# A change to a kernel

A Trainium2 kernel in raw Bass. Each change is traced through the code before it is run; then its result is given, and at the end why.

## The inputs

From the reference program:

~~~python
kernel_name = 'mk_xattn_ffn_d1_seqx_r8_d2ed59'
~~~

The reference program's inputs, by name, type and shape:

~~~text
x: float32 [8, 128, 256]
ctx_2048: float32 [8, 128, 256]
L0_xattn_Wq: float32 [256, 256]
L0_xattn_Wk: float32 [64, 256]
L0_xattn_Wv: float32 [64, 256]
L0_xattn_Wfc: float32 [256, 256]
L0_xattn_bfc: float32 [256]
L0_ffn_Wr: float32 [64, 256]
L0_ffn_router_bias: float32 [64]
L0_ffn_affinity: float32 [64, 4]
L0_ffn_te_W1: float32 [128, 256]
L0_ffn_te_b1: float32 [128]
L0_ffn_te_W2: float32 [4, 128]
L0_ffn_te_b2: float32 [4]
L0_ffn_Wg: float32 [64, 256, 64]
L0_ffn_Wu: float32 [64, 256, 64]
L0_ffn_Wd: float32 [64, 64, 256]
L0_ffn_Sg: float32 [2, 256, 256]
L0_ffn_Su: float32 [2, 256, 256]
L0_ffn_Sd: float32 [2, 256, 256]
~~~

## The kernel

This version passes the check below. Parts that the changes do not touch are left out, as marked.

~~~python
from contextlib import ExitStack
import concourse.bass as bass
from concourse import mybir
F32 = mybir.dt.float32
F32R = mybir.dt.float32r
I32 = mybir.dt.int32
ACT = mybir.ActivationFunctionType
ALU = mybir.AluOpType
AX_X = mybir.AxisListType.X
P = 128
B, T, D = 8, 128, 256
NC = D // P
HEADS, GROUPS = 32, 8
J = HEADS // GROUPS
HD = D // HEADS
STRIP = 32
SG = P // STRIP
NG = GROUPS // SG
E, F = 64, 64
TOPK = 4
H_SHARED = 256
N_SHARED = 2
ND = 4
TOK = B * T
HALF = TOK // 2
SHARED_UNITS = N_SHARED * H_SHARED // P
EXPERT_UNITS = E * F // P
UNITS = SHARED_UNITS + EXPERT_UNITS
SHARED_STEPS = 2 * SHARED_UNITS
EARLY = 3
EPS = 1e-5
SCALE = float(HD) ** -0.5
GUARD = 1e-8
FAR = 3.0e38
TOP = ("logits with bias", "eight largest", "four largest and fillers")
STRIKE = ("four largest struck out", "chosen")
COMBINE = ("sum of exp", "exp of the chosen", "their sum", "guarded sum", "one over it", "combine weights")
BY_EXPERT = ("combine weights by expert",)
GATE = ("domain logits", "their maximum", "domain logits less their maximum", "one over the domains' sum",
# ... lines 40 to 43 left out
LN_STEPS = 7
def gate_step(name):
    return GATE.index(name) + 1
def build(nc, x, ctx, Wq, Wk, Wv, Wfc, bfc, Wr, rbias, aff, W1, b1, W2, b2, Wg, Wu, Wd, Sg, Su, Sd,
          ident_d, onesel_d, jmask_d, out):
    c_dram = nc.dram_tensor("combine_scratch", (E, TOK), F32, kind="Internal").ap()
    with ExitStack() as stack:
        def sb(name, shape, dt=F32):
            return stack.enter_context(nc.sbuf_tensor(name, shape, dt))
        def sem(name):
            return stack.enter_context(nc.semaphore(name))
        bank = [stack.enter_context(nc.psum_tensor(f"bank{i}", [P, 512], F32)) for i in range(8)]
# ... lines 56 to 58 left out
        ACC = [bank[2:4], bank[4:6]]
# ... lines 60 to 149 left out
        NW = ["ident", "wq", "wkv", "onesel", "jmask", "wfc", "wr", "w1", "w2", "aff", "bfc", "b1", "b2", "rbias"]
# ... lines 151 to 163 left out
        a_w, a_xcT, a_qkv, a_V, a_kT, a_qT, a_exp, a_O, a_attnT, a_x2hi = (
            sem(f"a_{n}") for n in ("w", "xcT", "qkv", "V", "kT", "qT", "exp", "O", "attnT", "x2hi"))
        a_lg, a_h1, a_td, a_ex, a_sil, a_hhi, a_whi, a_yT = (sem(f"a_{n}") for n in ("lg", "h1", "td", "ex", "sil", "hhi", "whi", "yT"))
        (v_w, v_const, v_stats, v_xn, v_lo, v_qT, v_max, v_mhi, v_ml, v_D, v_rec, v_norm, v_x2, v_x2n, v_x2lo, v_ident) = (
            sem(f"v_{n}") for n in ("w", "const", "stats", "xn", "lo", "qT", "max", "mhi", "ml", "D", "rec", "norm",
                                    "x2", "x2n", "x2lo", "ident"))
        v_gate, v_su, v_h, v_hlo, v_yT, v_y = (sem(f"v_{n}") for n in ("gate", "su", "h", "hlo", "yT", "y"))
        g_const, g_zero, g_xb, g_ln, g_gate, g_wlo = (sem(f"g_{n}") for n in ("const", "zero", "xb", "ln", "gate", "wlo"))
        FIRST_N, LAST_N = -2, B + 1
        LOOP = (2, 6)
        def iterations(eng, body):
            def has(k):
                return 0 <= k < B
            for n in range(FIRST_N, LOOP[0]):
                body(n, n % 2, has)
            with eng.Fori(LOOP[0] // 2, LOOP[1] // 2) as t:
                n = 2 * t
                body(n, 0, lambda k: True)
                body(n + 1, 1, lambda k: True)
            for n in range(LOOP[1], LAST_N + 1):
                body(n, n % 2, has)
        SPLIT_AT = {-1: (0, 1), 0: (2,), 1: (3,)}
        SCORES_AT = ((0,),(1,),(2,),(3,),(4,5),(6,),(7,),())
        def n_is(n, value):
            return isinstance(n, int) and n == value
        def wait(eng, s, value):
            if isinstance(value, int) and value <= 0:
                return
            eng.wait_ge(s, value)
        block = stack.enter_context(nc.Block())
        @block.sync
        def _(sp):
            sp.dma_start(x_all[:, 0:D], x[0]).then_inc(x_first, 16)
            sp.dma_start(ident[:], ident_d).then_inc(arrived["ident"], 16)
            sp.dma_start(ctx_in[0][:], ctx[0]).then_inc(ctx_arrived[0], 16)
            sp.dma_start(wq_n[:], Wq.rearrange("(a p) i -> p a i", p=P)).then_inc(arrived["wq"], 16)
            sp.dma_start(wkv_n[0:64, :], Wk).then_inc(arrived["wkv"], 16)
            sp.dma_start(wkv_n[64:128, :], Wv).then_inc(arrived["wkv"], 16)
            sp.dma_start(x_all[:, D:].rearrange("p (b d) -> p b d", b=B - 1),
                         x[1:B].rearrange("b p d -> p b d")).then_inc(x_rest, 16)
            sp.dma_start(ctx_in[1][:], ctx[1]).then_inc(ctx_arrived[1], 16)
            sp.dma_start(onesel_raw[:], onesel_d).then_inc(arrived["onesel"], 16)
            sp.dma_start(jmask[:], jmask_d).then_inc(arrived["jmask"], 16)
            sp.dma_start(wfc_n[:], Wfc.rearrange("(a p) i -> p a i", p=P)).then_inc(arrived["wfc"], 16)
            sp.dma_start(wr_n[:], Wr).then_inc(arrived["wr"], 16)
            sp.dma_start(w1_n[:], W1).then_inc(arrived["w1"], 16)
            sp.dma_start(w2_n[:], W2).then_inc(arrived["w2"], 16)
# ... lines 211 to 214 left out
            sp.dma_start(rbias_b[:], rbias.rearrange("(a n) -> a n", a=1).broadcast_to([P, E])).then_inc(arrived["rbias"], 16)
            def load_unit(i, gate_up, down):
                for m in range(2):
                    dst = raw[i][:, m * D:(m + 1) * D]
                    src = gate_up[m]
                    if len(src.shape) == 4:
                        sp.dma_start(dst.rearrange("p (e c f) -> p e c f", e=2, c=NC), src).then_inc(raw_in[i], 16)
                    else:
                        sp.dma_start(dst.rearrange("p (c f) -> p c f", c=NC), src).then_inc(raw_in[i], 16)
                sp.dma_start(raw[i][:, 2 * D:3 * D], down).then_inc(raw_in[i], 16)
            def shared(u):
                s, h = divmod(u, H_SHARED // P)
                cols = slice(h * P, (h + 1) * P)
                return ([w[s, :, cols].rearrange("(p c) f -> p c f", c=NC) for w in (Sg, Su)],
                        Sd[s, h * P:(h + 1) * P, :])
            def experts(u):
                e = 2 * (u - SHARED_UNITS)
                return ([w[bass.ds(e, 2)].rearrange("e (p c) f -> p e c f", c=NC) for w in (Wg, Wu)],
                        Wd.rearrange("e f d -> (e f) d")[bass.ds(e * F, P), :])
            def load_combine(i, u):
                e = 2 * (u - SHARED_UNITS)
                for k in range(2):
                    sp.dma_start(cb[i][k * F:(k + 1) * F, :],
                                 c_dram[bass.ds(e + k, 1), :].broadcast_to([F, TOK])).then_inc(cb_in[i], 16)
            for u in range(2):
                load_unit(u, *shared(u))
            def load_ctx(t):
                for i in range(2):
                    sp.wait_ge(pe_T1, 2 * t + i - 1)
                    sp.dma_start(ctx_in[i][:], ctx.rearrange("b p d -> (b p) d")[bass.ds((2 * t + i) * P, P), :])\
                      .then_inc(ctx_arrived[i], 16)
            load_ctx(1)
            for u in range(2, SHARED_UNITS):
                sp.wait_ge(g_wlo, u - 1)
                load_unit(u % 2, *shared(u))
            with sp.Fori(2, B // 2) as t:
                load_ctx(t)
            for u in range(SHARED_UNITS, SHARED_UNITS + 2):
                wait(sp, g_wlo, u - 1)
                load_unit(u % 2, *experts(u))
            for h in range(2):
# ... lines 256 to 261 left out
            load_combine(1, SHARED_UNITS + 1)
            with sp.Fori((SHARED_UNITS + 2) // 2, (UNITS) // 2) as t:
                u = 2 * t
                for i in range(2):
                    sp.wait_ge(g_wlo, u + i - 1)
                    load_unit(i, *experts(u + i))
                    sp.wait_ge(v_h, 2 * (u + i) - 2)
# ... lines 269 to 275 left out
        def _(pool):
# ... lines 277 to 291 left out
                def step(out_, a, b, op):
                    nc.gpsimd.tensor_tensor(out_, a, b, op).then_inc(g_ln, 1)
                    done[0] = done[0] + 1
                    pool.wait_ge(g_ln, done[0])
# ... lines 296 to 303 left out
            def split(i, w, u, n_raw, used, pairs):
# ... lines 305 to 310 left out
                if pairs:
                    for m in range(2):
                        s = slice(m * D, (m + 1) * D)
                        order = "p (e c f) -> p c e f"
                        nc.gpsimd.tensor_tensor(wlo[w][:, s].rearrange("p (c e f) -> p c e f", c=NC, e=2),
                                                raw[i][:, s].rearrange(order, c=NC, e=2),
                                                whi[w][:, s].bitcast(F32).rearrange("p (c e f) -> p c e f", c=NC, e=2),
                                                ALU.subtract)
                else:
                    nc.gpsimd.tensor_tensor(gu_lo, gu, gu_hi, ALU.subtract)
                pool.wait_ge(a_whi, 2 * u + 2)
                wait(pool, pe_D, used)
                nc.gpsimd.tensor_tensor(wlo[w][:, 2 * D:3 * D], raw[i][:, 2 * D:3 * D],
                                        whi[w][:, 2 * D:3 * D].bitcast(F32), ALU.subtract).then_inc(g_wlo, 1)
            def body(n, odd, has):
                if n_is(n, FIRST_N):
                    pool.wait_ge(v_stats, 1)
                    deviations(0, 1, 0)
                    pool.wait_ge(v_stats, 2)
                    deviations(1, B, LN_STEPS)
                if has(n - 2):
                    k = n - 2
                    pool.wait_ge(v_stats, k + 3)
                    wait(pool, v_x2n, k)
                    deviations(LN2, LN2 + 1, LN_STEPS * (k + 2))
                if n_is(n, 0):
                    pool.wait_ge(x_rest, 16)
                    pool.wait_ge(arrived["bfc"], 16)
                    for b in range(B):
                        nc.gpsimd.tensor_tensor(xb_all[:, b * D:(b + 1) * D], x_all[:, b * D:(b + 1) * D], bfc_b[:],
                                                ALU.add).then_inc(g_xb, 1)
                if isinstance(n, int) and n in SPLIT_AT:
                    for u in SPLIT_AT[n]:
                        split(u % 2, u, u, 48 * (u // 2 + 1), 0, False)
            iterations(pool, body)
            pool.wait_ge(v_gate, gate_step("largest logit"))
# ... lines 347 to 349 left out
            for i in range(2):
                split(i, i, SHARED_UNITS + i, 24 * SHARED_UNITS + 48, SHARED_UNITS + i + 1, True)
            with pool.Fori((SHARED_UNITS + 2) // 2, (UNITS) // 2) as t:
                u = 2 * t
                for i in range(2):
                    split(i, i, u + i, 24 * u + 48, 2 * (u + i) - 2, True)
        @block.scalar
        def _(act):
# ... lines 358 to 360 left out
            def weights_hi(i, w, n_raw, used, pairs):
                act.wait_ge(raw_in[i], n_raw)
                wait(act, pe_U, used)
                for m in range(2):
                    s = slice(m * D, (m + 1) * D)
                    if pairs:
                        ins = nc.scalar.activation(whi[w][:, s].rearrange("p (c e f) -> p c e f", c=NC, e=2),
                                                   raw[i][:, s].rearrange("p (e c f) -> p c e f", c=NC, e=2), copy)
                    else:
                        ins = nc.scalar.activation(whi[w][:, s], raw[i][:, s], copy)
                ins.then_inc(a_whi, 1)
                wait(act, pe_D, used)
                nc.scalar.activation(whi[w][:, 2 * D:], raw[i][:, 2 * D:], copy).then_inc(a_whi, 1)
            def silu(v, i):
                act.wait_ge(pe_G, v + 1)
                wait(act, v_su, v - 1)
                nc.scalar.activation(sil[i][:], G_ps[:], ACT.Silu).then_inc(a_sil, 1)
            def hidden_hi(v, i):
                act.wait_ge(v_h, v + 1)
                wait(act, pe_D, v - 1)
                nc.scalar.activation(hhi[i][:], hh[i][:], copy).then_inc(a_hhi, 1)
            def body(n, odd, has):
# ... lines 383 to 395 left out
                for g in range(GROUPS):
                    if has(n):
                        act.wait_ge(pe_ST, 8 * n + g + 1)
                        wait(act, pe_PV, 2 * n - 1 + g // SG)
                        nc.scalar.activation(Pr[g], ST_ps[g % 2][:], exp, scale=SCALE).then_inc(a_exp, 1)
                    if isinstance(n, int) and n in SPLIT_AT and g == (4 if n < 0 else 7):
                        for u in SPLIT_AT[n]:
                            weights_hi(u % 2, u, 48 * (u // 2 + 1), 0, False)
                    if g == 2 and n_is(n, -1):
                        act.wait_ge(pe_w, 3)
                        nc.scalar.activation(wfcT[:], bank[4][:], copy).then_inc(a_w, 1)
                    if g == 0 and has(n - 1):
                        evac_O(n - 1, 1)
                    if g == 3 and (n_is(n, B) or n_is(n, B + 1)):
                        silu(n - B, (n - B) % 2)
                        hidden_hi(n - B, (n - B) % 2)
                    if g == 0 and has(n + 1):
                        k = n + 1
                        if isinstance(k, int) and k < 2:
                            act.wait_ge(g_const, 2)
                        act.wait_ge(a_qkv, k + 1)
                        nc.scalar.activation(Vw[1 - odd][:].rearrange("p (g r) -> p g r", g=GROUPS)[:, :, 0:HD],
                                             v_sb[:].rearrange("p (g d) -> p g d", g=GROUPS), copy).then_inc(a_V, 1)
                    if g == 3 and has(n + 2):
                        k = n + 2
                        act.wait_ge(pe_T1, k + 1)
                        wait(act, pe_PJ, k)
                        nc.scalar.activation(xcT[:], O_ps[0][:], copy).then_inc(a_xcT, 1)
                    if g == 4 and has(n - 2):
                        k = n - 2
                        act.wait_ge(pe_XT, k + 1)
                        nc.scalar.activation(xmT[:, :, bass.ds(k, 1)], O_ps[1][:, D:D + NC].rearrange("p (c a) -> p c a", a=1), copy)
                        nc.scalar.activation(x2hi[:, :, bass.ds(k * T, T)], O_ps[1][:, 0:D].rearrange("p (c t) -> p c t", c=NC),
                                             copy).then_inc(a_x2hi, 1)
                    if g == 4 and has(n - 1):
                        act.wait_ge(pe_AT, n)
                        wait(act, pe_FC, n - 1)
                        nc.scalar.activation(attnT[:], MB[:, 0:D], copy).then_inc(a_attnT, 1)
                    if g == 5 and has(n + 2):
                        k = n + 2
                        act.wait_ge(pe_PJ, k + 1)
                        wait(act, pe_QKT, 3 * k)
                        wait(act, a_V, k)
                        nc.scalar.activation(v_sb[:], MA[:, D + 64:D + 128], copy)
                        kv = krep[:].rearrange("p (g r d) -> p g r d", g=GROUPS, r=4)
                        nc.scalar.activation(kv[:, :, 0:2, :],
                                             MA[:, D:D + 64].rearrange("p (g a d) -> p g a d", g=GROUPS, a=1)
                                             .broadcast_to([P, GROUPS, 2, HD]), copy)
                        qv = qrep[:].rearrange("p (h r d) -> p h r d", h=HEADS, r=4)
                        nc.scalar.activation(qv[:, :, 0:4:2, :],
                                             MA[:, 0:D].rearrange("p (h a d) -> p h a d", h=HEADS, a=1)
                                             .broadcast_to([P, HEADS, 2, HD]), copy).then_inc(a_qkv, 1)
                    if g == 6 and has(n):
                        evac_O(n, 0)
            def evac_O(k, G):
                act.wait_ge(pe_PV, 2 * k + G + 1)
                wait(act, pe_OT, 2 * k - 1 + G)
                nc.scalar.activation(O_sb[G][:], O_ps[G][:], copy).then_inc(a_O, 1)
            iterations(act, body)
            silu(2, 0)
            act.wait_ge(pe_h1, 1)
            act.wait_ge(arrived["b1"], 16)
# ... lines 458 to 461 left out
            for v in range(EARLY, SHARED_STEPS):
# ... lines 463 to 473 left out
                if v == SHARED_STEPS - 2:
                    weights_hi(0, 0, 24 * SHARED_UNITS + 48, SHARED_UNITS + 1, True)
            def two_units(u, used_second):
                for i in range(2):
                    for half in range(2):
                        v = 2 * (u + i) + half
                        silu(v, half)
                        if half == 0:
                            weights_hi(1 - i, 1 - i, 24 * (u + 2 * i) + 48, 2 * (u + i) if i else used_second, True)
                        hidden_hi(v, half)
            two_units(SHARED_UNITS, SHARED_UNITS + 2)
            with act.Fori((SHARED_UNITS + 2) // 2, (UNITS - 2) // 2) as t:
                two_units(2 * t, 4 * t)
            for u in range(UNITS - 2, UNITS):
                for half in range(2):
                    silu(2 * u + half, half)
                    if half == 0 and u + 1 < UNITS:
                        weights_hi(1, 1, 24 * (UNITS - 2) + 48, 2 * u, True)
                    hidden_hi(2 * u + half, half)
            for half in range(2):
                act.wait_ge(pe_D, 2 * UNITS - 1 + half)
                nc.scalar.activation(yT[:, 0, half * HALF:(half + 1) * HALF], ACC[half][0][:], copy).then_inc(a_yT, 1)
        @block.vector
        def _(dve):
            def statistics(slot, row):
                return nc.vector.bn_stats(stats[:, slot].rearrange("p a s -> p (a s)"), row)
            def query_weights():
                dve.wait_ge(pe_w, 1)
                for cG in range(NC * NG):
                    last = nc.vector.tensor_copy(wqT[:, cG * P:(cG + 1) * P].rearrange("p (j s d) -> p j s d", j=J, s=SG),
                                                 bank[0][:, cG * P:(cG + 1) * P].rearrange("p (s j d) -> p j s d", j=J, s=SG))
                last.then_inc(v_w, 1)
            def layernorm(slot, src, dst, done):
                nc.vector.tensor_scalar(dst, src, moments[:, bass.ds(slot, 1), 0], rstd[:, bass.ds(slot, 1)],
                                        ALU.subtract, ALU.mult).then_inc(done, 1)
            def maximum(k, par, g):
                dve.wait_ge(pe_S, 8 * k + g + 1)
                nc.vector.tensor_reduce(mx[par][:, J * g:J * g + J], S_ps[g % 2][:].rearrange("p (j t) -> p j t", j=J),
                                        AX_X, ALU.max).then_inc(v_max, 1)
            def normalise(k, G):
                src = (MA, MB)[G][:].rearrange("p (j s r) -> p j s r", j=J, s=SG)
                dve.wait_ge(pe_OT, 2 * k + G + 1)
                r = rec[:, G, :].rearrange("p (j s a) -> p j s a", j=J, a=1)
                nc.vector.reciprocal(r, src[:, :, :, HD:HD + 1]).then_inc(v_rec, 1)
                dve.wait_ge(v_rec, 2 * k + G + 1)
                wait(dve, pe_AT, k)
                nc.vector.tensor_tensor(attn[:, G * P:(G + 1) * P].rearrange("p (s j d) -> p j s d", s=SG, j=J),
                                        src[:, :, :, 0:HD], r.broadcast_to([P, J, SG, HD]), ALU.mult).then_inc(v_norm, 1)
            def hidden(v, h, c=None, n_cb=None):
                dve.wait_ge(pe_U, v + 1)
                dve.wait_ge(a_sil, v + 1)
                if c is None:
                    nc.vector.tensor_tensor(hh[h][:], U_ps[:], sil[h][:], ALU.mult).then_inc(v_su, 1)
                    dve.wait_ge(v_su, v + 1)
                    nc.vector.engine_nop().then_inc(v_h, 1)
                else:
                    nc.vector.tensor_tensor(su[h][:], U_ps[:], sil[h][:], ALU.mult).then_inc(v_su, 1)
                    dve.wait_ge(v_su, v + 1)
                    dve.wait_ge(cb_first if n_is(v, SHARED_STEPS) else cb_in[c], n_cb)
                    nc.vector.tensor_tensor(hh[h][:], su[h][:], cb[c][:, h * HALF:(h + 1) * HALF],
                                            ALU.mult).then_inc(v_h, 1)
            def hidden_low(v, h):
                dve.wait_ge(a_hhi, v + 1)
                nc.vector.tensor_tensor(hlo[h][:], hh[h][:], hhi[h][:].bitcast(F32), ALU.subtract).then_inc(v_hlo, 1)
            def body(n, odd, has):
                k1 = n + 1
                if n_is(n, FIRST_N):
                    dve.wait_ge(x_first, 16)
                    statistics(0, x_all[:, 0:D]).then_inc(v_stats, 1)
# ... lines 543 to 557 left out
                if has(n + 2):
                    k = n + 2
                    dve.wait_ge(g_ln, LN_STEPS * (1 if n_is(k, 0) else 2))
                    wait(dve, pe_T1, k)
                    layernorm(k, x_all[:, bass.ds(k * D, D)], xn[:], v_xn)
# ... lines 563 to 566 left out
                for g in range(GROUPS):
                    if g in (1, 2) and has(n - 1):
                        normalise(n - 1, g - 1)
                    if g == 2 and n_is(n, FIRST_N):
                        query_weights()
                        dve.wait_ge(arrived["ident"], 16)
# ... lines 573 to 576 left out
                        last.then_inc(v_stats, 1)
                    if g == 0 and n_is(n, -1):
                        dve.wait_ge(arrived["onesel"], 16)
                        nc.vector.tensor_copy(onesel[:], onesel_raw[:]).then_inc(v_const, 1)
                    if g == 4 and n_is(n, 0):
                        dve.wait_ge(pe_w, 4)
                        nc.vector.tensor_copy(wrT[:], bank[5][:, 0:NC * E]).then_inc(v_w, 1)
# ... lines 584 to 588 left out
                        nc.vector.tensor_copy(w1T[:], bank[5][:, P:P + NC * P])
                        nc.vector.tensor_copy(w2T[:], bank[5][:, P + NC * P:P + NC * P + ND])
                        nc.vector.tensor_copy(affT[:], bank[5][0:ND, P + NC * P + 64:P + NC * P + 64 + E]).then_inc(v_w, 1)
                    if g == 1 and n_is(n, B + 1):
                        hidden(1, 1)
                    if g == 2 and n_is(n, B + 1):
                        hidden_low(1, 1)
                    if g == 3 and n_is(n, B):
                        hidden(0, 0)
                        hidden_low(0, 0)
                    if has(k1):
                        for i in SCORES_AT[g]:
                            maximum(k1, 1 - odd, i)
                    if g == 1 and has(n - 2):
                        k = n - 2
                        dve.wait_ge(g_ln, LN_STEPS * (k + 3))
                        wait(dve, pe_XT, k)
                        layernorm(LN2, xb_all[:, bass.ds(k * D, D)], x2n[:], v_x2n)
                    if g == 4 and has(n - 2):
                        k = n - 2
                        dve.wait_ge(a_x2hi, k + 1)
                        nc.vector.tensor_tensor(x2lo[:, :, bass.ds(k * T, T)], O_ps[1][:, 0:D].rearrange("p (c t) -> p c t", c=NC),
                                                x2hi[:, :, bass.ds(k * T, T)].bitcast(F32), ALU.subtract).then_inc(v_x2lo, 1)
                    if g == 5 and has(n + 2):
                        k = n + 2
                        dve.wait_ge(a_qkv, k + 1)
                        kv = krep[:].rearrange("p (g r d) -> p g r d", g=GROUPS, r=4)
                        nc.vector.tensor_tensor(kv[:, :, 2:4, :],
                                                MA[:, D:D + 64].rearrange("p (g a d) -> p g a d", g=GROUPS, a=1)
                                                .broadcast_to([P, GROUPS, 2, HD]), kv[:, :, 0:2, :].bitcast(F32), ALU.subtract)
                        qv = qrep[:].rearrange("p (h r d) -> p h r d", h=HEADS, r=4)
                        nc.vector.tensor_tensor(qv[:, :, 1:4:2, :],
                                                MA[:, 0:D].rearrange("p (h a d) -> p h a d", h=HEADS, a=1)
                                                .broadcast_to([P, HEADS, 2, HD]), qv[:, :, 0:4:2, :].bitcast(F32),
                                                ALU.subtract).then_inc(v_lo, 1)
                if has(k1):
                    dve.wait_ge(v_max, 8 * k1 + 8)
                    m = mx[1 - odd][:].rearrange("p (h a) -> p h a", a=1)
                    wait(dve, pe_MT, k1)
                    nc.vector.tensor_scalar(ml[:, 0, :, 0:1], m, -1.0, None, ALU.mult).then_inc(v_mhi, 1)
                    dve.wait_ge(v_mhi, k1 + 1)
                    nc.vector.scalar_tensor_tensor(out=ml[:, 0, :, 1:2], in0=m, scalar=-1.0, in1=ml[:, 0, :, 0:1].bitcast(F32),
                                                   op0=ALU.mult, op1=ALU.subtract).then_inc(v_ml, 1)
                if has(n - 1):
                    k = n - 1
                    dve.wait_ge(pe_FC, k + 1)
                    if isinstance(k, int) and k == 0:
# ... lines 636 to 640 left out
            def step(name, ins):
                steps.append(name)
                ins.then_inc(v_gate, 1)
                dve.wait_ge(v_gate, gate_step(name))
            def logits_sum():
                for i in range(2):
                    b = slice(i * B // 2, (i + 1) * B // 2)
                    dve.wait_ge(a_lg, i + 1)
                    last = nc.vector.tensor_tensor(lg[:, b, :], ACC[1][i][:].rearrange("p (b m e) -> p b m e", b=B // 2, m=2)[:, :, 1, :],
                                                   lg_hi[:, b, :], ALU.add)
                step("logits without the domains' share", last)
            def domains_in():
                dve.wait_ge(pe_td, 1)
                dve.wait_ge(arrived["b2"], 16)
                step("domain logits", nc.vector.tensor_tensor(td[:], MB[0:B, 0:ND], b2_b[:], ALU.add))
                step("their maximum", nc.vector.tensor_reduce(tdm[:], td[:], AX_X, ALU.max))
                step("domain logits less their maximum", nc.vector.tensor_scalar(td[:], td[:], tdm[:, 0:1], None, ALU.subtract))
            def domains_out():
                dve.wait_ge(a_td, 1)
                step("one over the domains' sum", nc.vector.reciprocal(tdr[:], tds[:]))
                step("half the domain shares", nc.vector.tensor_scalar(tdn[:], td[:], tdr[:, 0:1], 0.5, ALU.mult, ALU.mult))
            def domains_spread():
                dve.wait_ge(pe_tdT, 1)
                step("shares by domain", nc.vector.tensor_copy(tdT[:], MA[0:ND, 0:B]))
                step("shares for every token", nc.vector.tensor_copy(
                    tdb[:].rearrange("p (b t) -> p b t", b=B), tdT[:].rearrange("p (b a) -> p b a", a=1).broadcast_to([ND, B, T])))
            def logits_whole():
                dve.wait_ge(pe_dom, 1)
                dve.wait_ge(arrived["rbias"], 16)
                step("logits", nc.vector.tensor_tensor(lg[:], MB[:].rearrange("p (b e) -> p b e", b=B), lg[:], ALU.add))
                step("largest logit", nc.vector.tensor_reduce(lmax[:], lg[:], AX_X, ALU.max))
            def batches(h):
                return slice(h * B // 2, (h + 1) * B // 2)
            def over_experts(per_token):
                return per_token.rearrange("p (b a) -> p b a", a=1).broadcast_to([P, B // 2, E])
            def largest_biased(h):
                r = batches(h)
                step(("logits with bias", h), nc.vector.tensor_tensor(
                    lb[:, r, 0:E], lg[:, r], rbias_b[:].rearrange("p (a e) -> p a e", a=1).broadcast_to([P, B // 2, E]), ALU.add))
                for b in range(r.start, r.stop):
                    ins = nc.vector.max(top[:, b, :], lb[:, b, 0:E])
                step(("eight largest", h), ins)
                step(("four largest and fillers", h), nc.vector.memset(top[:, r, TOPK:8], FAR))
            def chosen(h):
                r = batches(h)
                for b in range(r.start, r.stop):
                    ins = nc.vector.match_replace(rep[:, b, :], top[:, b, :], lb[:, b, :], -FAR)
                step(("four largest struck out", h), ins)
                step(("chosen", h), nc.vector.tensor_tensor(sel[:, r], rep[:, r, 0:E], lb[:, r, 0:E], ALU.not_equal))
            def combine(h):
                r = batches(h)
                dve.wait_ge(a_ex, 1)
                step(("sum of exp", h), nc.vector.tensor_reduce(z_all[:, r], ex[:, r], AX_X, ALU.add))
                step(("exp of the chosen", h), nc.vector.tensor_tensor(ex[:, r], ex[:, r], sel[:, r], ALU.mult))
                step(("their sum", h), nc.vector.tensor_reduce(z_top[:, r], ex[:, r], AX_X, ALU.add))
                step(("guarded sum", h), nc.vector.scalar_tensor_tensor(out=z_all[:, r], in0=z_all[:, r], scalar=GUARD,
                                                                        in1=z_top[:, r], op0=ALU.mult, op1=ALU.add))
                step(("one over it", h), nc.vector.reciprocal(z_top[:, r], z_all[:, r]))
                step(("combine weights", h), nc.vector.tensor_tensor(cw[:, r], ex[:, r], over_experts(z_top[:, r]), ALU.mult))
            def combine_by_expert(h):
                dve.wait_ge(pe_cT, h + 1)
                step(("combine weights by expert", h), nc.vector.tensor_copy(cT[:, h * HALF:(h + 1) * HALF], (MA, MB)[h][0:E, :]))
            hidden(2, 0)
            hidden_low(2, 0)
            domains_in()
            domains_out()
            hidden(3, 1)
            logits_sum()
            domains_spread()
            hidden_low(3, 1)
            dve.wait_ge(g_const, 5)
            logits_whole()
            hidden(4, 0)
            largest_biased(0)
            hidden_low(4, 0)
            chosen(0)
            hidden(5, 1)
            largest_biased(1)
            hidden_low(5, 1)
            combine(0)
            hidden(6, 0)
            combine_by_expert(0)
            chosen(1)
            hidden_low(6, 0)
            combine(1)
            hidden(7, 1)
            combine_by_expert(1)
            hidden_low(7, 1)
            assert tuple(steps) == GATE, steps
            def two_units(u):
                for i in range(2):
                    for half in range(2):
                        v = 2 * (u + i) + half
                        hidden(v, half, i, 16 * (u - SHARED_UNITS) + 32)
                        hidden_low(v, half)
            two_units(SHARED_UNITS)
            with dve.Fori((SHARED_UNITS + 2) // 2, (UNITS) // 2) as t:
                two_units(2 * t)
            for half in range(2):
                dve.wait_ge(pe_D, 2 * UNITS - 1 + half)
                nc.vector.tensor_copy(yT[:, 1, half * HALF:(half + 1) * HALF], ACC[half][1][:]).then_inc(v_yT, 1)
            for q in range(4):
                dve.wait_ge(pe_Y, q + 1)
                nc.vector.tensor_tensor(y[:, 2 * q * D:(2 * q + 2) * D], Y_ps[q][:],
                                        xb_all[:, 2 * q * D:(2 * q + 2) * D], ALU.add).then_inc(v_y, 1)
        @block.tensor
        def _(pe):
            mm = nc.tensor.matmul
            def turn(out_, in_):
                k = in_.shape[0]
                return nc.tensor.transpose(out_, in_, ident[0:k, 0:k])
            def turn_parts(out_, in_):
                return nc.tensor.transpose(out_.bitcast(F32R), in_, ident_r[:])
            pe.wait_ge(arrived["ident"], 16)
            pe.wait_ge(arrived["wq"], 16)
# ... lines 756 to 777 left out
            def rows(s):
                return slice(s * STRIP, (s + 1) * STRIP)
            def product(out_, w_hi, w_lo, r_hi, r_lo, chunks, first, last_):
                n_ = 3 * len(chunks)
                i = 0
                for c in chunks:
                    for w, r in ((w_hi, r_hi), (w_hi, r_lo), (w_lo, r_hi)):
                        ins = mm(out_, w(c), r(c), start=(first and i == 0), stop=(last_ and i == n_ - 1))
                        i += 1
                return ins
            def gate_or_up(v, half, i, m):
                t = slice(half * HALF, (half + 1) * HALF)
                bank_, free, done = ((G_ps, a_sil, pe_G), (U_ps, v_su, pe_U))[m]
                wait(pe, free, v)
                product(bank_[:], lambda c: whi[i][:, m * D + c * P:m * D + (c + 1) * P],
                        lambda c: wlo[i][:, m * D + c * P:m * D + (c + 1) * P],
                        lambda c: x2hi[:, c, t], lambda c: x2lo[:, c, t], range(NC), True, True).then_inc(done, 1)
            def down(v, half, i, h, first=False, last_=False):
                pe.wait_ge(v_hlo, v + 1)
                for dh in range(NC):
                    ins = product(ACC[half][dh][:], lambda c: whi[i][:, 2 * D + dh * P:2 * D + (dh + 1) * P],
                                  lambda c: wlo[i][:, 2 * D + dh * P:2 * D + (dh + 1) * P],
                                  lambda c: hhi[h][:], lambda c: hlo[h][:], range(1), first, last_)
                ins.then_inc(pe_D, 1)
            def domains_hidden():
                pe.wait_ge(a_x2hi, B)
                for c in range(NC):
                    last = mm(MA[:, 0:B], w1T[:, c * P:(c + 1) * P], xmT[:, c, :], start=(c == 0), stop=(c == NC - 1))
                last.then_inc(pe_h1, 1)
            def shared_gate(v):
                half, u = divmod(v, SHARED_UNITS)
                if half == 0:
                    pe.wait_ge(g_wlo, u + 1)
                gate_or_up(v, half, u, 0)
            def shared_up(v):
                half, u = divmod(v, SHARED_UNITS)
                gate_or_up(v, half, u, 1)
            def shared_down(v):
                half, u = divmod(v, SHARED_UNITS)
                if v == SHARED_UNITS:
                    pe.wait_ge(v_gate, gate_step("logits without the domains' share"))
                down(v, half, u, v % 2, first=(u == 0))
            def body(n, odd, has):
                def scores_by_query(i):
# ... lines 822 to 831 left out
                    mm(S_ps[i % 2][:], qT[o][:, i * T:(i + 1) * T], kT[o][:, G * SG * T:(G + 1) * SG * T],
                       start=True, stop=True).then_inc(pe_S, 1)
                def scores_by_key(g):
                    G = g // SG
                    if g == 0:
                        pe.wait_ge(v_D, n + 1)
                        if isinstance(n, int) and n == 0:
                            pe.wait_ge(v_const, 1)
                    wait(pe, a_exp, 8 * n + g - 1)
                    mm(ST_ps[g % 2][:], kT[odd][:, g * T:(g + 1) * T], qT[odd][:, G * J * T:(G + 1) * J * T],
                       start=True, stop=False)
                    mm(ST_ps[g % 2][:], onesel[:, g * P:(g + 1) * P], Dm[:], start=False, stop=True).then_inc(pe_ST, 1)
                def values(k, par, G):
                    pe.wait_ge(a_V, k + 1)
                    pe.wait_ge(a_exp, 8 * k + SG * G + SG)
                    wait(pe, a_O, 2 * k - 1 + G)
                    if n_is(k, 0) and G == 1:
                        pe.wait_ge(v_w, 5)
                    if G == 1:
                        wait(pe, v_x2lo, k - 1)
                    for s in range(SG):
                        g = SG * G + s
                        last = mm(O_ps[G][rows(s), :], Vw[par][:, g * STRIP:(g + 1) * STRIP], Pr[g], start=True, stop=True)
                    last.then_inc(pe_PV, 1)
                def heads_by_query(k, G):
                    pe.wait_ge(a_O, 2 * k + G + 1)
                    for j in range(J):
                        last = turn((MA, MB)[G][:, j * P:(j + 1) * P], O_sb[G][:, j * T:(j + 1) * T])
                    last.then_inc(pe_OT, 1)
                def query_operand(k, G):
                    for j in range(J):
                        last = turn_parts((MA, MB)[G][:, j * T:(j + 1) * T], qrep[:, (G * J + j) * P:(G * J + j + 1) * P])
                    last.then_inc(pe_QKT, 1)
                if has(n + 1):
                    k = n + 1
                    pe.wait_ge(v_lo, k + 1)
                    if n_is(k, 0):
                        pe.wait_ge(v_ident, 1)
                    wait(pe, v_max, 8 * k - 1)
# ... lines 871 to 879 left out
                if has(n - 1):
                    values(n - 1, 1 - odd, 1)
                if has(n + 1):
                    wait(pe, v_x2, n - 1)
                    query_operand(n + 1, 1)
                for g in range(GROUPS):
                    if g == 2 and n_is(n, -1):
                        later_weights()
                    if has(n):
                        scores_by_key(g)
                    if g == 1 and has(n - 1):
                        if has(n + 1):
                            pe.wait_ge(a_qT, n + 2)
                        heads_by_query(n - 1, 0)
                    if g == 2 and has(n - 1):
                        if has(n + 1):
                            pe.wait_ge(v_qT, n + 2)
                        else:
                            pe.wait_ge(v_x2, n - 1)
                        heads_by_query(n - 1, 1)
                    if g == 4 and n_is(n, B + 1):
                        shared_gate(2)
                        shared_up(2)
                    if g == 3 and has(n + 2):
                        k = n + 2
                        pe.wait_ge(ctx_arrived[odd], 8 * (k - odd) + 16)
                        if has(n - 1):
                            pe.wait_ge(a_O, 2 * n - 1)
                        if n_is(n, -1):
                            pe.wait_ge(a_w, 2)
                        pe.wait_ge(v_xn, k + 1)
                        for c in range(NC):
                            turn(O_ps[0][:, c * T:(c + 1) * T], xn[:, c * P:(c + 1) * P])
                        for c in range(NC):
                            last = turn(O_ps[0][:, D + c * T:D + (c + 1) * T], ctx_in[odd][:, c * P:(c + 1) * P])
                        last.then_inc(pe_T1, 1)
                    if g == 4 and has(n - 2):
                        k = n - 2
                        pe.wait_ge(v_x2n, k + 1)
                        if isinstance(k, int) and k == 0:
                            pe.wait_ge(g_const, 4)
                        if has(n - 1):
                            pe.wait_ge(a_O, 2 * n)
                        else:
                            pe.wait_ge(v_x2lo, n - 2)
                        for c in range(NC):
                            turn(O_ps[1][:, c * T:(c + 1) * T], x2n[:, c:D:NC])
                        for c in range(NC):
                            last = mm(O_ps[1][:, D + c:D + c + 1], x2n[:, c:D:NC], inv_t[:, 0:1], start=True, stop=True)
                        last.then_inc(pe_XT, 1)
                        if n_is(n, B + 1):
                            shared_down(1)
                            domains_hidden()
                    if g == 4 and n_is(n, B):
                        shared_gate(1)
                    if g == 4 and has(n - 1):
                        pe.wait_ge(v_norm, 2 * n)
                        for c in range(NC):
                            last = turn(MB[:, c * T:(c + 1) * T], attn[:, c * P:(c + 1) * P])
                        last.then_inc(pe_AT, 1)
                    if g == 5 and has(n + 2):
                        k = n + 2
                        pe.wait_ge(a_xcT, k + 1)
                        if n_is(k, 0):
                            pe.wait_ge(v_w, 1)
                            pe.wait_ge(a_w, 1)
                        if has(n - 1):
                            pe.wait_ge(v_norm, 2 * (n - 1) + 1)
                        elif has(n + 1):
                            pe.wait_ge(a_qT, n + 2)
                        for c in range(NC):
                            mm(MA[:, 0:D], xcT[:, c * T:(c + 1) * T], wqT[:, c * D:(c + 1) * D], start=(c == 0), stop=(c == NC - 1))
                        for c in range(NC):
                            last = mm(MA[:, D:D + P], xcT[:, D + c * T:D + (c + 1) * T], wkvT[:, c * P:(c + 1) * P],
                                      start=(c == 0), stop=(c == NC - 1))
                        last.then_inc(pe_PJ, 1)
                    if g == 5 and has(n):
                        values(n, odd, 0)
                    if g == 7 and n_is(n, B):
                        shared_up(1)
                    if g == 7 and has(n - 1):
                        pe.wait_ge(a_attnT, n)
                        for c in range(NC):
                            last = mm(MB[:, 0:D], attnT[:, c * T:(c + 1) * T], wfcT[:, c * D:(c + 1) * D],
                                      start=(c == 0), stop=(c == NC - 1))
                        last.then_inc(pe_FC, 1)
                    if has(n + 1):
                        for i in SCORES_AT[g]:
                            scores_by_query(i)
                if n_is(n, B - 1):
                    shared_gate(0)
                    shared_up(0)
                if n_is(n, B):
                    shared_down(0)
            iterations(pe, body)
            def logits():
                pe.wait_ge(v_x2lo, B)
                for b in range(B):
                    o = ACC[1][b // (B // 2)][:, (b % (B // 2)) * 2 * E:(b % (B // 2) + 1) * 2 * E]
                    parts = [(c, xs) for c in range(NC) for xs in (x2hi, x2lo)]
                    for i, (c, xs) in enumerate(parts):
                        last = mm(o, xs[:, c, b * T:(b + 1) * T], wrT_hl[:, c].rearrange("p m e -> p (m e)"),
                                  start=(i == 0), stop=(i == len(parts) - 1))
                    if b % (B // 2) == B // 2 - 1:
                        last.then_inc(pe_lg, 1)
            def domains_logits():
                pe.wait_ge(a_h1, 1)
                mm(MB[0:B, 0:ND], h1T[:], w2T[:], start=True, stop=True).then_inc(pe_td, 1)
            def domains_turn():
                pe.wait_ge(v_gate, gate_step("half the domain shares"))
                turn(MA[0:ND, 0:B], tdn[:]).then_inc(pe_tdT, 1)
            def domains_share():
                pe.wait_ge(v_gate, gate_step("shares for every token"))
                for b in range(B):
                    last = mm(MB[:, b * E:(b + 1) * E], tdb[:, b * T:(b + 1) * T], affT[:], start=True, stop=True)
                last.then_inc(pe_dom, 1)
            def combine_turn(h):
                pe.wait_ge(v_gate, gate_step(("combine weights", h)))
                for i in range(B // 2):
                    last = turn((MA, MB)[h][0:E, i * T:(i + 1) * T], cw[:, h * B // 2 + i, :])
                last.then_inc(pe_cT, 1)
            logits()
            domains_logits()
            gate = {(3, 1): domains_turn, (4, 0): domains_share, (6, 0): lambda: combine_turn(0), (7, 0): lambda: combine_turn(1)}
            for v in range(EARLY, SHARED_STEPS):
                for part, piece in enumerate((shared_gate, shared_up, lambda v: shared_down(v - 1))):
                    piece(v)
                    if (v, part) in gate:
                        gate[v, part]()
            def two_units(u, first=False, final=False):
                for i in range(2):
                    pe.wait_ge(g_wlo, u + i + 1)
                    for half in range(2):
                        v = 2 * (u + i) + half
                        gate_or_up(v, half, i, 0)
                        gate_or_up(v, half, i, 1)
                        if first and i + half == 0:
                            shared_down(v - 1)
                        else:
                            down(v - 1, 1 - half, i if half else 1 - i, 1 - half, last_=(final and i == 1 and half == 1))
            two_units(SHARED_UNITS, first=True)
            with pe.Fori((SHARED_UNITS + 2) // 2, UNITS // 2 - 1) as t:
                two_units(2 * t)
            two_units(UNITS - 2, final=True)
            down(2 * UNITS - 1, 1, 1, 1, last_=True)
            for q in range(4):
                pe.wait_ge(a_yT, q // 2 + 1)
                pe.wait_ge(v_yT, q // 2 + 1)
                for b in (2 * q, 2 * q + 1):
                    for dh in range(NC):
                        last = turn(Y_ps[q][:, (b % 2) * D + dh * P:(b % 2) * D + (dh + 1) * P],
                                    yT[:, dh, b * T:(b + 1) * T])
                last.then_inc(pe_Y, 1)
_INS = ["x", "ctx_2048", "L0_xattn_Wq", "L0_xattn_Wk", "L0_xattn_Wv", "L0_xattn_Wfc", "L0_xattn_bfc", "L0_ffn_Wr",
        "L0_ffn_router_bias", "L0_ffn_affinity", "L0_ffn_te_W1", "L0_ffn_te_b1", "L0_ffn_te_W2", "L0_ffn_te_b2",
        "L0_ffn_Wg", "L0_ffn_Wu", "L0_ffn_Wd", "L0_ffn_Sg", "L0_ffn_Su", "L0_ffn_Sd"]
def kernel(**inputs):
    import numpy as _np
    import concourse.bacc as _bacc
    from concourse import mybir as _mybir
    from concourse.bass_utils import run_bass_kernel_spmd as _run
    nc = _bacc.Bacc("TRN2", target_bir_lowering=False, num_devices=1)
    arrays = {f"in_{n}": _np.ascontiguousarray(inputs[n]) for n in _INS}
    rows = _np.arange(2 * HEADS)
    group = rows // (2 * SG * J) * SG + rows // 2 % SG
    arrays["const_ident"] = _np.eye(P, dtype=_np.float32)
    arrays["const_onesel"] = _np.repeat((group[:, None] == _np.arange(GROUPS)[None]).astype(_np.float32), P, axis=1)
    arrays["const_jmask"] = (rows[:, None] // (2 * SG) % J == _np.arange(J)[None]).astype(_np.float32)
    args = [nc.dram_tensor(n, a.shape, _mybir.dt.from_np(a.dtype), kind="ExternalInput").ap() for n, a in arrays.items()]
    out = nc.dram_tensor("out_0", (B, T, D), _mybir.dt.float32, kind="ExternalOutput").ap()
    build(nc, *args, out)
    result = _run(nc, [arrays], core_ids=[0])
    return result.results[0]["out_0"]
~~~

## The check

Each version is built for the chip and then run in the instruction-level simulator with its race detector on. The run must end, and the outputs must be finite and agree with the reference within bounds. A version can fail by a data race, a semaphore race, a deadlock, NaN or inf, wrong values, a read of memory that it has not written, or a refusal by the build. The simulator fills memory that was never written with NaN and refuses most reads of bytes that still belong to an earlier tile. The race detector takes semaphore waits and drains, with what follows from them, as order. Queue order serves between TensorE's matmuls and transposes, except in the row-tile case below; on another engine it does not order a compute instruction's write after an earlier compute instruction's read, whatever the distance. It also counts as data races, when nothing orders them, two engines on one PSUM bank and 32-partition quadrant, reads included; two matmuls from different row tiles of one tiling mode into one bank and quadrant; and two Pool instructions in which different Q7 cores both read or both write the same 16 partitions, the cores being counted from each operand's start partition. A wait on an engine's compute instruction covers its earlier compute instructions. Most reads of SBUF or PSUM bytes last written under another tensor's name are refused, padding included.

## Change 1, to the kernel above

~~~diff
--- before.py
+++ after.py
@@ -184,6 +184,10 @@
                 body(n, n % 2, has)
         SPLIT_AT = {-1: (0, 1), 0: (2,), 1: (3,)}
         SCORES_AT = ((0,),(1,),(2,),(3,),(4,5),(6,),(7,),())
+        def turn_at(n):
+            return 1 if n_is(n, -1) else 3
+        def project_at(n):
+            return 3 if n_is(n, -1) else 5
         def n_is(n, value):
             return isinstance(n, int) and n == value
         def wait(eng, s, value):
@@ -416,7 +420,7 @@
                         act.wait_ge(a_qkv, k + 1)
                         nc.scalar.activation(Vw[1 - odd][:].rearrange("p (g r) -> p g r", g=GROUPS)[:, :, 0:HD],
                                              v_sb[:].rearrange("p (g d) -> p g d", g=GROUPS), copy).then_inc(a_V, 1)
-                    if g == 3 and has(n + 2):
+                    if g == turn_at(n) and has(n + 2):
                         k = n + 2
                         act.wait_ge(pe_T1, k + 1)
                         wait(act, pe_PJ, k)
@@ -431,7 +435,7 @@
                         act.wait_ge(pe_AT, n)
                         wait(act, pe_FC, n - 1)
                         nc.scalar.activation(attnT[:], MB[:, 0:D], copy).then_inc(a_attnT, 1)
-                    if g == 5 and has(n + 2):
+                    if g == project_at(n) and has(n + 2):
                         k = n + 2
                         act.wait_ge(pe_PJ, k + 1)
                         wait(act, pe_QKT, 3 * k)
@@ -609,7 +613,7 @@
                         dve.wait_ge(a_x2hi, k + 1)
                         nc.vector.tensor_tensor(x2lo[:, :, bass.ds(k * T, T)], O_ps[1][:, 0:D].rearrange("p (c t) -> p c t", c=NC),
                                                 x2hi[:, :, bass.ds(k * T, T)].bitcast(F32), ALU.subtract).then_inc(v_x2lo, 1)
-                    if g == 5 and has(n + 2):
+                    if g == project_at(n) and has(n + 2):
                         k = n + 2
                         dve.wait_ge(a_qkv, k + 1)
                         kv = krep[:].rearrange("p (g r d) -> p g r d", g=GROUPS, r=4)
@@ -722,10 +726,10 @@
             combine_by_expert(0)
             chosen(1)
             hidden_low(6, 0)
+            hidden(7, 1)
             combine(1)
-            hidden(7, 1)
+            hidden_low(7, 1)
             combine_by_expert(1)
-            hidden_low(7, 1)
             assert tuple(steps) == GATE, steps
             def two_units(u):
                 for i in range(2):
@@ -900,7 +904,7 @@
                     if g == 4 and n_is(n, B + 1):
                         shared_gate(2)
                         shared_up(2)
-                    if g == 3 and has(n + 2):
+                    if g == turn_at(n) and has(n + 2):
                         k = n + 2
                         pe.wait_ge(ctx_arrived[odd], 8 * (k - odd) + 16)
                         if has(n - 1):
@@ -937,7 +941,7 @@
                         for c in range(NC):
                             last = turn(MB[:, c * T:(c + 1) * T], attn[:, c * P:(c + 1) * P])
                         last.then_inc(pe_AT, 1)
-                    if g == 5 and has(n + 2):
+                    if g == project_at(n) and has(n + 2):
                         k = n + 2
                         pe.wait_ge(a_xcT, k + 1)
                         if n_is(k, 0):
@@ -1000,13 +1004,13 @@
                 last.then_inc(pe_cT, 1)
             logits()
             domains_logits()
-            gate = {(3, 1): domains_turn, (4, 0): domains_share, (6, 0): lambda: combine_turn(0), (7, 0): lambda: combine_turn(1)}
+            gate = {(3, 1): domains_turn, (4, 0): domains_share, (6, 2): lambda: combine_turn(0)}
             for v in range(EARLY, SHARED_STEPS):
                 for part, piece in enumerate((shared_gate, shared_up, lambda v: shared_down(v - 1))):
                     piece(v)
                     if (v, part) in gate:
                         gate[v, part]()
-            def two_units(u, first=False, final=False):
+            def two_units(u, first=False):
                 for i in range(2):
                     pe.wait_ge(g_wlo, u + i + 1)
                     for half in range(2):
@@ -1014,13 +1018,24 @@
                         gate_or_up(v, half, i, 0)
                         gate_or_up(v, half, i, 1)
                         if first and i + half == 0:
+                            combine_turn(1)
+                        if first and i + half == 0:
                             shared_down(v - 1)
                         else:
-                            down(v - 1, 1 - half, i if half else 1 - i, 1 - half, last_=(final and i == 1 and half == 1))
+                            down(v - 1, 1 - half, i if half else 1 - i, 1 - half)
             two_units(SHARED_UNITS, first=True)
             with pe.Fori((SHARED_UNITS + 2) // 2, UNITS // 2 - 1) as t:
                 two_units(2 * t)
-            two_units(UNITS - 2, final=True)
+            for i in range(2):
+                pe.wait_ge(g_wlo, UNITS - 1 + i)
+                for half in range(2):
+                    v = 2 * (UNITS - 2 + i) + half
+                    for m in range(2):
+                        gate_or_up(v, half, i, m)
+                    if i == 0:
+                        down(v - 1, 1 - half, 1 - half, 1 - half)
+            down(2 * UNITS - 3, 1, 0, 1)
+            down(2 * UNITS - 2, 0, 1, 0, last_=True)
             down(2 * UNITS - 1, 1, 1, 1, last_=True)
             for q in range(4):
                 pe.wait_ge(a_yT, q // 2 + 1)
~~~

### Trace

1. Hunks in order.
- New helpers: `turn_at(n)` gives 1 at n=-1, else 3; `project_at(n)` gives 3 at n=-1, else 5.
- Scalar: the `xcT` evacuation of `O_ps[0]` and the `v_sb`/`krep`/`qrep` evacuation of `MA` move to those g values (semaphores pe_T1, a_xcT, pe_PJ, a_qkv).
- Vector: the low parts of `krep`/`qrep` move to `project_at(n)` (v_lo).
- Vector tail: `hidden(7, 1)` goes before `combine(1)`, and `hidden_low(7, 1)` before `combine_by_expert(1)` (v_su, v_h, v_hlo, v_gate, pe_cT).
- Tensor: the x/ctx turns into `O_ps[0]` and the projections into `MA` move likewise (pe_T1, pe_PJ).
- Tensor: `combine_turn(0)` moves from (6, 0) to (6, 2); `combine_turn(1)` moves from (7, 0) to after the two products of v=8.
- Tensor tail: the last two units are written out, with the downs of v=69 and v=70 after the gate/up of v=71.

2. The helpers. `turn_at` refers to `n_is`, which is defined just below it but before any call, so the closure resolves. Inside Fori, n is not an int, so `isinstance(n, int) and n == value` is False and 3 and 5 result. Only n=-1 changes, where k = n + 2 = 1. The Fori bodies are as before.

3. Tensor queue at n=-1. has(-1) is False, has(0) and has(1) are True, has(-2) and has(-3) are False. In the g loop:
- g=0: `scores_by_query(0)`.
- g=1, new: the turn block. It waits `ctx_arrived[odd]` with odd = 1, so 8*(1-1)+16 = 16, met by the first load of `ctx_in[1]`. has(n-1) is False. Then `if n_is(n, -1): pe.wait_ge(a_w, 2)`, then `v_xn` 2, the turns, and pe_T1 becomes 2.
- g=2: `later_weights()`.
- g=3, new: the projection, waiting a_xcT 2.
Earlier the turn block stood at g=3, after `later_weights()`. It now stands before it. Question: who brings a_w to 2?

4. Increments of a_w. The printed one is in the Scalar body: `if g == 2 and n_is(n, -1): act.wait_ge(pe_w, 3)`, then `nc.scalar.activation(wfcT[:], bank[4][:], copy).then_inc(a_w, 1)`. The projection for k=0 (n=-2) waits `pe.wait_ge(v_w, 1)` and `pe.wait_ge(a_w, 1)`. Its operands are `wqT`, which Vector writes with v_w 1, and `wkvT`, whose copy must therefore be a_w 1. That copy lies among the lines left out. With the first increment belonging to `wkvT`, the `wfcT` copy at n=-1, g=2 is the second. The wait for 2 also fits its purpose: `wfcT` is read out of bank[4], and the turn is the PSUM write held back until that evacuation is over.

5. The Scalar queue at n=-1. At g=0 has(n+1) gives the `Vw` copy for k=0. At g=1 the moved block now comes: `act.wait_ge(pe_T1, k + 1)` with k=1, so pe_T1 ≥ 2. Only at g=2 does `act.wait_ge(pe_w, 3)` and the `wfcT` copy follow. pe_T1 counts one per turn block: k=0 at n=-2 makes 1, and k=1 at n=-1 makes 2.
So Tensor at g=1 waits a_w ≥ 2 before it raises pe_T1 to 2, while Scalar at g=1 waits pe_T1 ≥ 2 before it can reach the instruction that raises a_w to 2. Each engine has one instruction stream, and a wait in it holds what follows.

6. A second cycle is present even without Scalar's wait. The `wfcT` copy waits pe_w 3. `query_weights` takes pe_w 1, and the `wrT` copy takes pe_w 4 at n=0. `later_weights()` is the call that transposes the later weights; its body is left out. As it is issued at g=2 on Tensor, behind the a_w wait at g=1, pe_w 3 would be unreachable if it is raised there. The cycle of step 5 does not need that.

7. Could a left-out line raise a_w to 2 earlier? Scalar's omitted lines before the g loop hold some work, `wkvT` probably among it. For a second early increment to exist, the `wfcT` copy would be the third, and the explicit wait for 2 at n=-1 would guard something unrelated to bank[4]. Nothing printed supports that. Even then, `later_weights` at g=2 would be issued after the turn into `O_ps[0]`. The bank names of `O_ps` are left out, so that alternative is not followed.

8. Vector at n=-1. The low-part block at g=3 waits a_qkv 2, which Scalar raises at g=3 from pe_PJ 2. Both lie behind the stopped queues, so Vector stops there too or earlier. Nothing on Vector raises a_w or pe_T1, so it cannot break the cycle.

9. Combine hunks. `combine_turn(0)` at (6, 2) follows `shared_down(5)`, whose v_hlo 6 comes from `hidden_low(5, 1)`, before `combine(0)`. Then Vector's `hidden(6, 0)` needs pe_U 7, issued at (6, 1), and `combine_by_expert(0)` needs pe_cT 1, issued at (6, 2). This closes.
For `combine_turn(1)`, the product for v=8 into `U_ps` waits v_su 8, raised by `hidden(7, 1)`. That now precedes `combine(1)`, so the wait is met and the gate step follows. Had `hidden(7, 1)` stayed behind, order would still hold on Vector; the move only brings it forward. `hidden_low(7, 1)` waits a_hhi 8, whose `hidden_hi` waits pe_D 6, met by `shared_down(5)`. This closes. For the `hlo[1]` rewrite the same pe_D 6 covers the earlier reader.

10. Tensor tail. UNITS = 4 + 32 = 36. For i=0: v=68 then down(67, 1, 1, 1), and v=69 then down(68, 0, 0, 0), the same arguments as before. For i=1: g_wlo 36 needs Pool's pe_D 2*35-2 = 68, met by down(67). Gate 71 needs a_sil 71. Scalar passes `hidden_hi(69)` on pe_D 68 and then `silu(70)`. Up 71 needs v_su 71; Vector's `hidden_low(69)` needs a_hhi 70, which is met. `hidden_hi(70)` needs pe_D 69, met by down(68). `hidden_hi(71)` needs pe_D 70, which is down(69), issued after v=71 without depending on it. The downs keep their order 69, 70, 71 and `last_` falls on 70 and 71 as before. This closes.

11. Weighing. The combine and tail moves hold. The turn moved to g=1 at n=-1 sits ahead of the only printed source of its a_w 2. Scalar's matching block at g=1 sits ahead of the same source, so Tensor holds Scalar and Scalar holds Tensor on every schedule. No race or wrong value is reached before that, since up to the stop each queue runs as in the passing kernel. The remaining doubt is the unseen a_w increment of step 7. The forecast is a hang.

Verdict before the run: it deadlocks (chance of passing: 4 in 100).

### Result

The version deadlocked.

~~~text
DeadlockException: Deadlock detected!
simulate(): machine quiescent with 18 timeline(s) still parked — deadlock:
  core 0 I-1211: parked on SemWait { wait: SyncWait { sync_type: semaphore, id: 130, ant_name: Some("pe_S"), wait_mode: sem_ge_imm, wait_value: Some(2), wait_reg: None }, receive_overhead_ns: 7 }
  core 0 I-1975: parked on SemWait { wait: SyncWait { sync_type: semaphore, id: 148, ant_name: Some("a_w"), wait_mode: sem_ge_imm, wait_value: Some(2), wait_reg: None }, receive_overhead_ns: 12 }
  core 0 I-277: parked on SemWait { wait: SyncWait { sync_type: semaphore, id: 164, ant_name: Some("a_whi"), wait_mode: sem_ge_imm, wait_value: Some(1), wait_reg: None }, receive_overhead_ns: 35 }
[cut]
~~~

## Trying a fix

Step 5 found it: the line parked on a_w 2 is Tensor's wait in the turn block at n=-1, g=1; the copy behind it stands at g=2 on Scalar. The line parked on pe_S 2 is Vector's second maximum. Both the copy and step 6's later_weights() must precede the turn.

~~~diff
--- before.py
+++ after.py
@@ -406,5 +406,5 @@
                         for u in SPLIT_AT[n]:
                             weights_hi(u % 2, u, 48 * (u // 2 + 1), 0, False)
-                    if g == 2 and n_is(n, -1):
+                    if g == turn_at(n) and n_is(n, -1):
                         act.wait_ge(pe_w, 3)
                         nc.scalar.activation(wfcT[:], bank[4][:], copy).then_inc(a_w, 1)
@@ -888,5 +888,5 @@
                     query_operand(n + 1, 1)
                 for g in range(GROUPS):
-                    if g == 2 and n_is(n, -1):
+                    if g == turn_at(n) and n_is(n, -1):
                         later_weights()
                     if has(n):
~~~

At n=-1, g=1, Tensor now issues later_weights() before the a_w wait, and Scalar copies wfcT before waiting for pe_T1 2. Both guarded orders of the passing kernel return, with the turn and projection still early. The new risk is a wait inside the unprinted later_weights() for work that follows the second score product, which now comes after it. The combine and tail hunks appear to close, so a pass is likely. Chance of passing: 85 in 100.

The patched version passed the check.

The pass confirms that the cycle is gone and shows no second fault (simulator only; not run on a chip). The patch cures the fault and keeps every move of the change. At n=-1 it gives up the second score product's place before `later_weights()`. That `later_weights()` "must precede the turn" rests on left-out lines: likely it raises pe_w 3. The two edits were not tested apart.

## Why change 1 failed

The rule comes from the code: an in-order stream cannot pass a wait when an increment that the wait needs stands behind it, or stands behind another engine's wait that itself needs, directly or through further engines, something behind the first wait. Before the change `later_weights()` and the `wfcT` copy stood at g=2 and both turn blocks at g=3, so each queue met the supplier first. A chip would hang too (not run); the Trainium skill's page on debugging hangs names an unsatisfiable set of semaphore waits as a cause.

The trace in hindsight. The trace's forecast was right, and step 5 decided it. Step 4 inferred from left-out Scalar lines that the `wkvT` copy gives the first count of a_w, and its remark on the purpose of the wait is a guess. Step 6 rests on the unseen body of `later_weights`, which it says. The result settles the doubt of step 7: a_w had not reached 2 when Tensor parked. Step 8's "or earlier" is the case: Vector parks at g=1. The patched version keeps the combine and tail moves of steps 9 and 10, and it passed with them.

To carry over. When a block with a wait moves earlier in one engine's stream, find the instruction that raises that semaphore to the awaited count. Check that it does not stand behind the moved block on the same engine, or, on another engine, behind a wait that needs the block's result or anything queued after it, directly or through further engines.
